# A change to a kernel

A Trainium2 kernel in raw Bass. Each change is traced through the code before it is run; then its result is given, and at the end why.

## The inputs

From the reference program:

~~~python
kernel_name = 'mk_decoder_postln_d2_seqx_r8_2e1848'
~~~

The reference program's inputs, by name, type and shape:

~~~text
x: float32 [4, 512, 128]
ctx_1024: float32 [4, 32, 128]
mask_1x1xSxS2_if1: int32 [1, 1, 512, 32]
L0_attn_W_in: float32 [512, 128]
L0_attn_conv_w: float32 [256, 1, 4]
L0_attn_conv_b: float32 [256]
L0_attn_W_x: float32 [129, 256]
L0_attn_A_log: float32 [64]
L0_attn_D: float32 [256]
L0_attn_W_out: float32 [128, 256]
L0_xattn_conv_w: float32 [4, 128, 128]
L0_xattn_conv_b: float32 [128]
L0_ffn_w_gate: float32 [512, 128]
L0_ffn_w_up: float32 [512, 128]
L0_ffn_w_down: float32 [128, 512]
L1_attn_W_key: float32 [128, 128]
L1_attn_W_query: float32 [128, 128]
L1_attn_W_value: float32 [128, 128]
L1_attn_W_proj: float32 [128, 128]
L1_xattn_wq: float32 [128, 128]
L1_xattn_bq: float32 [128]
L1_xattn_wk: float32 [128, 128]
L1_xattn_bk: float32 [128]
L1_xattn_wv: float32 [128, 128]
L1_xattn_bv: float32 [128]
L1_xattn_wo: float32 [128, 128]
L1_xattn_bo: float32 [128]
L1_ffn_shared_w1: float32 [512, 128]
L1_ffn_shared_w2: float32 [128, 512]
L1_ffn_experts_w1: float32 [8, 512, 128]
L1_ffn_experts_w2: float32 [8, 128, 512]
L1_ffn_gate_w: float32 [8, 128]
~~~

## The kernel

This version passes the check below. Parts that the changes do not touch are left out, as marked.

~~~python
from contextlib import ExitStack
import numpy as np
import concourse.bass as bass
from concourse import mybir
ALU = mybir.AluOpType
ACT = mybir.ActivationFunctionType
AX = mybir.AxisListType
F32 = mybir.dt.float32
BF16 = mybir.dt.bfloat16
I32 = mybir.dt.int32
B, T, D = 4, 512, 128
P = 128
NT = T // P
DI = 2 * D
NC = DI // P
DS = 64
TAPS = 4
NLEV = 8
CTX = 32
COMP = 8
KEEP = 256
FF = 512
FC = FF // P
H, HD = 16, 8
NPAIR = H // 2
HG = 8
PARTS = 6
NE = 8
SLICES = NE + 1
EPS = 1e-5
MAGIC = 1.5 * 2.0 ** 23
NEG = -1e30
PRODUCTS = [(0, 0), (0, 1), (1, 0), (0, 2), (2, 0), (1, 1)]
LEVELS_A = [64, 16, 4]
LEVELS_B = [32, 8, 2, 1]
SCORE_SCALE = (1.0 / D) * HD ** -0.5
FRONT_LINKS = 45
BACK_LINKS = 25
E_SLOTS = 11
SLOTS = E_SLOTS + SLICES * FC
ATT_UNITS = H + 2
KEY_TILES = ((0,), (1, 3), (2,))
FRONT_AT = [8, 11, 12, 13, 14, 15, 16, 17] + [ATT_UNITS + slot for slot in
                                     [0, 1, 2, 3, 4, 6, 7, 8, 12, 13, 14, 16, 17, 18, 20, 23, 25] + list(range(34, 34 + HG)) + [45]]
CROSS_SCALE = HD ** -0.5
PROJ_SCALE = 1.0 / D
def decoder(nc, a, out):
    with ExitStack() as ctx:
        def sb(name, shape, dt=F32):
            return ctx.enter_context(nc.sbuf_tensor(name, shape, dt))
        def sem(name):
            return ctx.enter_context(nc.semaphore(name))
        names = {}
        def resident(name, dt=F32):
            names[name] = sb("s_" + name, list(a[name].shape), dt)
            return names[name]
        def share(name, size):
            region = sb(name, [P, size])
            def view(at, shape, dt=F32):
                n = int(np.prod(shape)) // (1 if dt == F32 else 2)
                flat = region[:, at:at + n]
                if dt != F32:
                    flat = flat.bitcast(dt)
                dims = [f"d{i}" for i in range(len(shape))]
                if len(shape) == 1:
                    return flat
                return flat.rearrange(f"p ({' '.join(dims)}) -> p {' '.join(dims)}",
                                      **{d: v for d, v in zip(dims[1:], shape[1:])})
            return view
        one = share("region1", 5120)
        two = share("region2", 3072)
# ... lines 72 to 88 left out
        ident = resident("ident")
        identb = resident("identb", BF16)
        ones = resident("ones")
        cconv = resident("cconv")
# ... lines 93 to 96 left out
        w_q = resident("w_q")
        w_k = resident("w_k")
        w_v = resident("w_v")
        w_p = resident("w_p")
        tri_q = resident("tri_q", BF16)
        tri_k = resident("tri_k", BF16)
        pick = resident("pick", BF16)
        c_q = resident("c_q")
        c_k = resident("c_k")
        c_v = resident("c_v")
        c_o = resident("c_o")
        rows = resident("rows")
        hmask = resident("hmask")
        vmask = resident("vmask")
        mask = resident("mask", I32)
        experts = sb("experts", [P, 3, 2 * FF])
        wgate = resident("wgate")
        before = resident("before")
# ... lines 115 to 166 left out
        dsc = sb("dsc", [P, NT])
        part = [[two(256 * (3 * s + i), [T], BF16) for i in range(3)] for s in range(2)]
        rest = [two(1536 + 512 * s, [T]) for s in range(2)]
        stack = [sb(f"stack{s}", [P, NPAIR, T], BF16) for s in "kq"]
        smax = sb("smax", [P, 2, NT, HG])
        srest = sb("srest", [P, 2, NT, HG])
        sparts = sb("sparts", [P, 2, NT, 3, HG], BF16)
        mT = sb("mT", [3 * HG, 2, T], BF16)
        prob = three(0, [2, 3, T])
        rden = four(2048, [T])
        att = sb("att", [P, T])
        ctx4 = sb("ctx4", [P, 4, CTX])
        kcol = sb("kcol", [P, CTX])
# ... lines 180 to 199 left out
        bank = [ctx.enter_context(nc.psum_tensor(f"bank{i}", [P, 512], F32)) for i in range(8)]
        def tiles(t, n=P):
            return t.rearrange("p (a n) -> p a n", n=n)
# ... lines 203 to 207 left out
        pool_early = sem("pool_early")
# ... lines 209 to 265 left out
        v_sb = sem("v_sb")
# ... lines 267 to 272 left out
        s_max = sem("s_max")
        mp_ready = sem("mp_ready")
        mT_ps = sem("mT_ps")
        mT_sb = sem("mT_sb")
# ... lines 277 to 301 left out
        gsub_ready = sem("gsub_ready")
        gexp_ready = sem("gexp_ready")
        h_ps = sem("h_ps")
        h_act = sem("h_act")
        e_ps = sem("e_ps")
        e_added = sem("e_added")
        cp_scaled = sem("cp_scaled")
        x_loaded = sem("x_loaded")
        tok_loaded = sem("tok_loaded")
        e_loaded = [sem(f"e_loaded{n}") for n in range(3)]
        stored = sem("stored")
        block = ctx.enter_context(nc.Block())
        order = ["w_in", "conv_w", "chan", "w_bb", "w_cc", "w_bdt", "alog", "lev_a", "lev_b", "suf", "ident",
                 "lmask", "w_out", "ctxT", "ones", "cconv", "cols", "wg", "wu", "wd", "identb", "w_q", "w_k",
                 "w_v", "w_p", "tri_q", "tri_k", "pick", "c_q", "c_k", "c_v", "c_o", "rows", "hmask", "vmask", "mask",
                 "wgate", "before"]
        late = order[order.index("w_q"):]
        assert sorted(order + ["xT", "xtok", "w12"]) == sorted(a)
        def arrived(engine, *which):
            for n in which:
                engine.wait_ge(loaded[n], 16)
        def halves(engine, attention, back, front):
            for n in range(len(FRONT_AT)):
                front(0, n)
            with engine.Fori(0, B - 1) as b:
                for unit in range(ATT_UNITS + SLOTS):
                    if unit < ATT_UNITS:
                        attention(b, unit)
                    else:
                        back(b, unit - ATT_UNITS)
                    for n, at in enumerate(FRONT_AT):
                        if at == unit:
                            front(b + 1, n)
            for unit in range(ATT_UNITS):
                attention(B - 1, unit)
            for slot in range(SLOTS):
                back(B - 1, slot)
        @block.sync
        def _(sp):
            sp.dma_start(xT[:], a["xT"][0]).then_inc(x_loaded, 16)
            sp.dma_start(xtok[:], a["xtok"][0]).then_inc(tok_loaded, 16)
            for n in order:
                sp.dma_start(names[n][:], a[n]).then_inc(loaded_late if n in late else loaded[n], 16)
            for e in range(3):
                sp.dma_start(experts[:, e], a["w12"][e]).then_inc(e_loaded[e], 16)
            def attention(b, unit):
                if unit == 0 and not isinstance(b, int):
                    sp.dma_start(xT[:], a["xT"][b + 1]).then_inc(x_loaded, 16)
                    sp.dma_start(xtok[:], a["xtok"][b + 1]).then_inc(tok_loaded, 16)
            def front(i, n):
                if n == 24:
                    for k, ready in enumerate((part0, part1, part2)):
                        for s in range(2):
                            sp.wait_ge(ready, 2 * i + (s + 1))
                            for g, which in enumerate(PRODUCTS):
                                if which[s] == k:
                                    for par in range(2):
                                        base = 64 * par + HD * g
                                        sp.dma_start(stack[s][base:base + HD, :, :],
                                                     part[s][k][64 * par:64 * par + 64, :]).then_inc(stacked, 16)
            def back(b, slot):
                if slot == SLOTS - 1:
                    sp.wait_ge(x_ready[5], NT * b + NT)
                    sp.dma_start(out[b], xs[5][:]).then_inc(stored, 16)
            halves(sp, attention, back, front)
            sp.wait_ge(stored, 16 * (B + 1))
        @block.gpsimd
        def _(pool):
            pool.memset(minus_half[:], -0.5).then_inc(pool_early, 1)
            pool.memset(xin[:, :, 0:TAPS - 1], 0.0).then_inc(pool_early, 1)
            pool.memset(vpad[:], 0.0).then_inc(pool_early, 1)
            pool.wait_ge(pool_early, 3)
            for h in range(H):
                lo = 64 + HD * (h % HG)
                pool.memset(vpad[:, :, h, lo:lo + HD], 1.0).then_inc(pool_early, 1)
            pool.memset(sparts[:], 0.0).then_inc(stored, 16)
            pool.wait_ge(stored, 16)
            def rstd_of(half, pass_, k):
                pool.wait_ge(var_ready[half], 3 * pass_ + k)
                pool.tensor_tensor(rstd[half][:], var[half][:], minus_half[:], ALU.pow).then_inc(rstd_ready[half], 1)
            def attention(b, unit):
                if unit == H + 1:
                    rstd_of(1, b, 1)
            def front(i, n):
                if n in (4, 5):
                    if n == 4:
                        pool.wait_ge(b_ready, i + 1)
                    for t in (2 * (n - 4), 2 * (n - 4) + 1):
                        pool.wait_ge(dec_ready, NT * i + (t + 1))
                        pool.tensor_tensor(bt[:, t], dec[:, t],
                                           bs[:, None, t * P:(t + 1) * P].broadcast_to([P, 4, P]),
                                           ALU.mult).then_inc(bt_ready, 1)
                if n in (8, 9, 10, 11):
                    t = n - 8
                    if t == 0:
                        pool.wait_ge(z_act, 2 * i + 2)
                    pool.wait_ge(ya_ready, NT * i + (t + 1))
                    pool.tensor_tensor(ya[:, :, t * P:(t + 1) * P], ya[:, :, t * P:(t + 1) * P],
                                       zs[:, :, t * P:(t + 1) * P], ALU.mult).then_inc(yg_ready, 1)
                if n == 12:
                    rstd_of(0, i, 1)
                if n == 15:
                    rstd_of(0, i, 2)
                if 17 <= n < 20:
                    for t in ((0, 1), (2,), (3,))[n - 17]:
                        pool.wait_ge(hq_magic, NT * i + (t + 1))
                        pool.sem_inc(pool_passed)
                        pool.tensor_scalar(hq[:, t], hid[:, t], MAGIC, None, ALU.subtract).then_inc(hq_ready, 1)
                if n == 22:
                    rstd_of(0, i, 3)
                if n == 24:
                    for s in range(2):
                        pool.wait_ge(rest0, 2 * i + (s + 1))
                        pool.sem_inc(pool_passed)
                        pool.tensor_copy(part[s][1][:], rest[s][:]).then_inc(part1, 1)
                        pool.wait_ge(part1, 2 * i + (s + 1))
                        pool.tensor_tensor(part[s][2][:], rest[s][:], part[s][1][:], ALU.subtract).then_inc(part2, 1)
            def back(b, slot):
                if slot == 1:
                    pool.wait_ge(x_ready[3], NT * b + NT)
                    pool.tensor_tensor(x4b[:], xs[3][:], rows[:, None, 1].broadcast_to([P, NT, D]),
                                       ALU.add).then_inc(x4b_ready, 1)
                if slot == 3:
                    for t in range(NT):
                        pool.wait_ge(cs_kept, NT * b + (t + 1))
                        pool.tensor_tensor(pc[:, t], pc[:, t], mfill[:, None, t].broadcast_to([P, H, CTX]),
                                           ALU.add).then_inc(cs_full, 1)
                if slot == 4:
                    for t in range(NT):
                        pool.wait_ge(cs_max, NT * b + (t + 1))
                        pool.tensor_tensor(pc[:, t], pc[:, t], cmax[:, t, :, None].broadcast_to([P, H, CTX]),
                                           ALU.subtract).then_inc(cs_sub, 1)
                if slot == 8:
                    rstd_of(1, b, 2)
                if slot == SLOTS - 1:
                    rstd_of(1, b, 3)
            halves(pool, attention, back, front)
        @block.scalar
        def _(act):
            def do(out_, in_, func, **kw):
                return nc.scalar.activation(out_, in_, func, **kw)
# ... lines 443 to 445 left out
            act.wait_ge(pool_early, 2)
            def turn_maxima(b, hg):
                act.wait_ge(mT_ps, 2 * b + (hg + 1))
                do(mT[:, hg], bank[2][0:3 * HG].bitcast(BF16)[:, 0:T], ACT.Copy).then_inc(mT_sb, 1)
            def attention(b, h):
                if h < H:
                    if h >= 2:
                        act.wait_ge(pv_done, H * b + (h - 1))
                    for j, n in enumerate((512, 512, 256)):
                        act.wait_ge(st_ps, 3 * H * b + (3 * h + j + 1))
                        do(prob[:, h % 2, j, 0:n], bank[4 + (3 * h + j) % 2][:, 0:n], ACT.Exp,
                           scale=SCORE_SCALE).then_inc(prob_ready, 1)
                if h == HG - 1:
                    turn_maxima(b, 1)
# ... lines 460 to 534 left out
            def back(b, slot):
                if slot == 1:
                    act.wait_ge(xT_ps[3], b + 1)
                    do(turned_b[:], bank[5][:], ACT.Copy).then_inc(xT_sb[3], 1)
                if slot == 2:
                    act.wait_ge(cq_ps, b + 1)
                    do(qT[:], bank[6][:], ACT.Identity, bias=cols[:, 1:2]).then_inc(cq_sb, 1)
                if slot == 4:
                    for t in range(NT):
                        act.wait_ge(cs_sub, NT * b + (t + 1))
                        do(pc[:, t], pc[:, t], ACT.Exp).then_inc(cp_ready, 1)
                if slot == 6:
                    for t in range(NT):
                        act.wait_ge(cpT_ps, NT * b + (t + 1))
                        do(pT[:, :, t * P:(t + 1) * P], tiles(bank[4 + t]), ACT.Copy).then_inc(cpT_sb, 1)
                if slot == 9:
                    act.wait_ge(xT_ps[4], b + 1)
                    do(turned_b[:], bank[7][:], ACT.Copy).then_inc(xT_sb[4], 1)
                if slot == 7:
                    act.wait_ge(co_ps, b + 1)
                    do(att[:], bank[4][:], ACT.Copy).then_inc(co_ready, 1)
                if slot == 10:
                    silu(b, 0, 0)
                    silu(b, 0, 1)
                if slot == E_SLOTS + 3:
                    act.wait_ge(gsub_ready, b + 1)
                    do(gexp[:], glog[:], ACT.Exp).then_inc(gexp_ready, 1)
                if slot >= E_SLOTS:
                    e, t = divmod(slot - E_SLOTS, FC)
                    if e == 0 and t == 0:
                        silu(b, 0, 2)
                        silu(b, 0, 3)
                    if e + 1 < SLICES:
                        silu(b, e + 1, t)
                    if t == 1 and e > 0:
                        next_slice(b, e - 1)
                if slot == SLOTS - 1:
                    next_slice(b, SLICES - 1)
            def next_slice(b, e):
                if not isinstance(b, int) or e + 3 < SLICES:
                    act.wait_ge(e_ps, SLICES * b + (e + 1))
                    act.dma_start(experts[:, e % 3], a["w12"][(e + 3) % SLICES]).then_inc(e_loaded[e % 3], 16)
            def silu(b, e, c):
                act.wait_ge(h_ps, SLICES * FC * b + (e * FC + c + 1))
                if e >= 2:
                    act.wait_ge(e_ps, SLICES * b + (e - 1))
                do(act_h[:, e % 2, c], bank[4 + c % 2][:], ACT.Silu).then_inc(h_act, 1)
            halves(act, attention, back, front)
        @block.vector
        def _(dve):
            V = nc.vector
            step = [0]
            def link(instruction):
                instruction.then_inc(early, 1)
                step[0] += 1
                dve.wait_ge(early, step[0])
# ... lines 591 to 613 left out
            def front_chain(i, instruction):
                instruction.then_inc(front_link, 1)
                links["front"] += 1
                dve.wait_ge(front_link, FRONT_LINKS * i + links["front"])
            def back_chain(b, instruction):
                instruction.then_inc(back_link, 1)
                links["back"] += 1
                dve.wait_ge(back_link, BACK_LINKS * b + links["back"])
            def norm(half, chain, pass_, k):
                rows_in = (res, res_b)[half]
                for t in range(NT):
                    last = V.bn_stats(stats[half][:, t], rows_in[:, t])
                chain(pass_, last)
                dve.sem_inc(dve_passed)
                for t in range(NT):
                    last = V.bn_aggr(mv[half][:, t], stats[half][:, t])
                chain(pass_, last)
                V.tensor_scalar(var[half][:], mv[half][:, :, 1], EPS, None, ALU.add).then_inc(var_ready[half], 1)
                dve.wait_ge(rstd_ready[half], 3 * pass_ + (k - 3 * half))
                if k == 4:
                    dve.wait_ge(stored, 16 * pass_ + 16)
                for t in range(NT):
                    V.tensor_scalar(xs[k - 1][:, t], rows_in[:, t], mv[half][:, t, 0:1], rstd[half][:, t:t + 1],
                                    ALU.subtract, ALU.mult).then_inc(x_ready[k - 1], 1)
            def row_maxima(b, h):
                hg, hl = divmod(h, HG)
                for j, (ta, tb) in enumerate(((3, None), (2, 0), (1, None))):
                    n = 3 * h + j
                    dve.wait_ge(s_ps, 3 * H * b + (n + 1))
                    src = bank[n % 2]
                    last = V.tensor_reduce(smax[:, hg, ta, hl:hl + 1], src[:, 0:(ta + 1) * P], AX.X, ALU.max)
                    if tb is not None:
                        last = V.tensor_reduce(smax[:, hg, tb, hl:hl + 1], src[:, 384:512], AX.X, ALU.max)
                    last.then_inc(s_max, 1)
            def split_maxima(chain, b, hg):
                dve.wait_ge(s_max, 3 * H * b + 3 * HG * (hg + 1))
                chain(b, V.tensor_copy(sparts[:, hg, :, 0], smax[:, hg]))
                chain(b, V.tensor_tensor(srest[:, hg], smax[:, hg], sparts[:, hg, :, 0], ALU.subtract))
                chain(b, V.tensor_copy(sparts[:, hg, :, 1], srest[:, hg]))
                V.tensor_tensor(sparts[:, hg, :, 2], srest[:, hg], sparts[:, hg, :, 1],
                                ALU.subtract).then_inc(mp_ready, 1)
            def attended(b, hg):
                dve.wait_ge(pv_done, H * b + HG * (hg + 1))
                if hg:
                    dve.wait_ge(att_ready, 2 * b + hg)
                back_chain(b, V.reciprocal(rden[0:64], bank[6 + hg][64:128]))
                V.tensor_tensor(att[64 * hg:64 * hg + 64], bank[6 + hg][0:64], rden[0:64],
                                ALU.mult).then_inc(att_ready, 1)
            def attention(b, h):
                if h == 0:
                    links["back"] = 0
                if h < HG:
                    row_maxima(b, HG + h)
                if h == HG - 1:
                    split_maxima(back_chain, b, 1)
                if h == HG + 1:
                    attended(b, 0)
                if h == H:
                    attended(b, 1)
                if h == H + 1:
                    dve.wait_ge(proj_ps, b + 1)
                    back_chain(b, V.scalar_tensor_tensor(out=res_b[:], in0=tiles(bank[4]), scalar=PROJ_SCALE,
                                                         in1=xs[2][:], op0=ALU.mult, op1=ALU.add))
                    norm(1, back_chain, b, 4)
            def decayed(i, t):
                dve.wait_ge(dec_ready, NT * i + (t + 1))
                front_chain(i, V.tensor_copy(last_dec[:, t:t + 1], dec[0:DS, t, 3, P - 1:P]))
                dve.wait_ge(bt_ready, NT * i + (t + 1))
                V.tensor_tensor(dec[:, t], dec[:, t], cs[:, None, t * P:(t + 1) * P].broadcast_to([P, 4, P]),
                                ALU.mult).then_inc(ct_ready, 1)
            def state(i, t):
                dve.wait_ge(hp_ready, 3 * i + (t + 1))
                if t == 0:
                    V.tensor_copy(hst[:, 0], bank[3][0:DS, 0:DI]).then_inc(h_ready, 1)
                else:
                    dve.wait_ge(h_ready, 3 * i + t)
                    V.scalar_tensor_tensor(out=hst[:, t], in0=hst[:, t - 1], scalar=last_dec[:, t:t + 1],
                                           in1=bank[3][0:DS, 0:DI], op0=ALU.mult, op1=ALU.add).then_inc(h_ready, 1)
            def mixing(i, t):
                dve.wait_ge(lev_ready, NT * i + (t + 1))
                if t > 0:
                    dve.wait_ge(mix_ready, NT * i + t)
                V.tensor_tensor(mm[:, 0:4], tiles(bank[0]), lmask[:, 0:4], ALU.mult)
                V.tensor_tensor(mm[:, 4:8], tiles(bank[1]), lmask[:, 4:8], ALU.mult).then_inc(masked, 1)
                dve.wait_ge(masked, NT * i + (t + 1))
                V.tensor_reduce(mix[:, t], mm[:].rearrange("p l n -> p n l"), AX.X, ALU.add).then_inc(mix_ready, 1)
            def skip(i, t):
                dve.wait_ge(y_ready, NT * i + (t + 1))
                for c in range(NC):
                    last = V.scalar_tensor_tensor(out=ya[:, c, t * P:(t + 1) * P], in0=xc[:, c, t * P:(t + 1) * P],
                                                  scalar=chan[:, c, 1:2], in1=bank[2][:, c * P:(c + 1) * P],
                                                  op0=ALU.mult, op1=ALU.add)
                last.then_inc(ya_ready, 1)
            def hidden(i, t):
                dve.wait_ge(g_act, NT * i + (t + 1))
                V.scalar_tensor_tensor(out=hid[:, t], in0=bank[2 if t % 2 == 0 else 0][:], scalar=gsc[:, t, 1:2],
                                       in1=gact[:, t % 2], op0=ALU.mult, op1=ALU.mult).then_inc(hid_ready, 1)
                dve.wait_ge(hid_ready, NT * i + (t + 1))
                front_chain(i, V.tensor_reduce(hmax[:, t:t + 1], hid[:, t], AX.X, ALU.max, apply_absolute_value=True))
                front_chain(i, V.tensor_scalar(hmax[:, t:t + 1], hmax[:, t:t + 1], 1e-5, None, ALU.max))
                front_chain(i, V.reciprocal(hinv[:, t:t + 1], hmax[:, t:t + 1]))
                front_chain(i, V.tensor_scalar(hinv[:, t:t + 1], hinv[:, t:t + 1], 127.0, None, ALU.mult))
                V.tensor_scalar(hid[:, t], hid[:, t], hinv[:, t:t + 1], MAGIC, ALU.mult, ALU.add).then_inc(hq_magic, 1)
            def front(i, n):
# ... lines 718 to 739 left out
                if n == 2:
                    dve.wait_ge(ln_dt, i + 1)
                    V.scalar_tensor_tensor(out=dts[:, 3], in0=btok[:, :, DS], scalar=0.0, in1=dts[:, 2],
                                           op0=ALU.max, op1=ALU.add).then_inc(dt_ready, 1)
                    dve.wait_ge(dt_ready, i + 1)
                    for t in range(NT):
# ... lines 746 to 777 left out
                if n == 15:
# ... lines 779 to 789 left out
                    front_chain(i, last)
                    V.tensor_scalar(xq[:], xqf[:], MAGIC, None, ALU.subtract).then_inc(xq_ready, 1)
                    V.tensor_scalar(gsc[:, :, 0], amax[:], wscale[:, 0:1], 1.0 / 127.0, ALU.mult, ALU.mult)
                    V.tensor_scalar(gsc[:, :, 1], amax[:], wscale[:, 1:2], 1.0 / 127.0, ALU.mult,
                                    ALU.mult).then_inc(gsc_ready, 1)
                    dve.wait_ge(kcol_ready, i + 1)
                    V.tensor_tensor(kblk[:], kcol[:, None].broadcast_to([P, H, CTX]),
                                    hmask[:, :, None].broadcast_to([P, H, CTX]), ALU.mult).then_inc(kv_blk, 1)
                    dve.wait_ge(ckv_ps, 2 * i + 2)
                    front_chain(i, V.tensor_tensor(vrow[:], bank[3][:, 0:D], rows[:, 0], ALU.add))
                    V.tensor_tensor(vblk[:], vrow[:, None].broadcast_to([P, 4, D]), vmask[:], ALU.mult).then_inc(kv_blk, 1)
                    dve.wait_ge(gsc_ready, i + 1)
                if 17 <= n < 20:
# ... lines 803 to 813 left out
                if n == 24:
                    for s in range(2):
                        dve.wait_ge(part0, 2 * i + (s + 1))
                        V.tensor_tensor(rest[s][:], bank[1 + s][:], part[s][0][:], ALU.subtract).then_inc(rest0, 1)
                    dve.wait_ge(v_ps, i + 1)
                    for hg in range(2):
                        for t in range(NT):
                            last = V.tensor_copy(diagonal(vpad, t, hg), bank[3][:, t * P + hg * 64:t * P + hg * 64 + 64]
                                                 .rearrange("p (h d) -> p h d", d=HD))
                    last.then_inc(v_sb, 1)
                if 25 <= n < 25 + HG:
                    row_maxima(i, n - 25)
# ... lines 826 to 828 left out
            def back(b, slot):
# ... lines 830 to 834 left out
                if slot == 4:
                    for t in range(NT):
                        dve.wait_ge(cs_full, NT * b + (t + 1))
                        V.tensor_reduce(cmax[:, t], pc[:, t], AX.X, ALU.max).then_inc(cs_max, 1)
                if slot == 5:
                    for t in range(NT):
# ... lines 841 to 855 left out
                if slot == E_SLOTS + 2:
# ... lines 857 to 870 left out
                    V.tensor_tensor(glog[:], glog[:], gtop[:, :, None].broadcast_to([P, NT, NE]),
                                    ALU.subtract).then_inc(gsub_ready, 1)
                if slot == E_SLOTS + 4:
                    dve.wait_ge(gexp_ready, b + 1)
# ... lines 875 to 880 left out
                if slot >= E_SLOTS and sub == FC - 1:
                    dve.wait_ge(e_ps, SLICES * b + (e + 1))
                    src = bank[6 + e % 2]
                    if e == 0:
                        V.tensor_tensor(moe[:], tiles(src), xs[4][:], ALU.add).then_inc(e_added, 1)
                    else:
                        dve.wait_ge(e_added, SLICES * b + e)
# ... lines 888 to 899 left out
        def _(pe):
# ... lines 901 to 903 left out
            mmul(bank[7][:, 0:3], ones[:], wabs[:], start=True, stop=True).then_inc(pe_early, 1)
            arrived(pe, "w_in", "w_bb", "w_cc", "w_bdt", "lev_a", "lev_b", "suf", "ident", "w_out", "cconv", "identb")
            pe.wait_ge(loaded_late, 16 * len(late))
            pe.wait_ge(pool_early, 3 + H)
            def turn(pass_, k, bk):
                for t in range(NT):
                    pe.wait_ge(x_ready[k - 1], NT * pass_ + (t + 1))
                    last = nc.tensor.transpose(bank[bk][:, t * P:(t + 1) * P], xs[k - 1][:, t], ident[:])
                last.then_inc(xT_ps[k - 1], 1)
            def at(h):
                return slice(64 * (h % 2), 64 * (h % 2) + PARTS * HD)
            def scores(b, h, j):
                n = 3 * h + j
                if n >= 2:
                    pe.wait_ge(s_max, 3 * H * b + (n - 1))
                for i, t in enumerate(((3,), (2, 0), (1,))[j]):
                    lo, w = 384 * i, (t + 1) * P
                    dst = bank[n % 2]
                    mmul(dst[:, lo:lo + w], stack[1][at(h), h // 2, t * P:(t + 1) * P],
                         stack[0][at(h), h // 2, 0:w], start=True, stop=False)
                    last = mmul(dst[:, lo + w - P:lo + w], identb[:], tri_q[:], start=False, stop=True)
                last.then_inc(s_ps, 1)
            def maxima(b, hg):
                pe.wait_ge(mp_ready, 2 * b + (hg + 1))
                for t in range(NT):
                    last = nc.tensor.transpose(bank[2][0:3 * HG].bitcast(BF16)[:, t * P:(t + 1) * P],
                                               sparts[:, hg, t].rearrange("p a h -> p (a h)"), identb[:])
                last.then_inc(mT_ps, 1)
            def turned_scores(b, h, j):
                if h % HG == 0 and j == 0:
                    pe.wait_ge(mT_sb, 2 * b + (h // HG + 1))
                n = 3 * h + j
                if n >= 2:
                    pe.wait_ge(prob_ready, 3 * H * b + (n - 1))
                dst = bank[4 + n % 2]
                for i, t in enumerate(KEY_TILES[j]):
                    lo, w = 384 * i, T - t * P
                    mmul(dst[:, lo:lo + w], stack[0][at(h), h // 2, t * P:(t + 1) * P],
                         stack[1][at(h), h // 2, t * P:T], start=True, stop=False)
                    mmul(dst[:, lo:lo + w], pick[:, h % HG], mT[:, h // HG, t * P:T], start=False, stop=False)
                    last = mmul(dst[:, lo:lo + P], identb[:], tri_k[:], start=False, stop=True)
                last.then_inc(st_ps, 1)
            def weigh(b, h, j):
                dst = bank[6 + h // HG]
                pe.wait_ge(prob_ready, 3 * H * b + (3 * h + j + 1))
                for i, t in enumerate(KEY_TILES[j]):
                    last = mmul(dst[:, t * P:T], vpad[:, t, h], prob[:, h % 2, j, 384 * i:384 * i + T - t * P],
                                start=h % HG == 0 and t == 0, stop=h % HG == HG - 1 and t == 2)
                if j == 2:
                    last.then_inc(pv_done, 1)
            def attention(b, h):
                if h == 0:
                    pe.wait_ge(v_sb, b + 1)
                for j in range(3):
                    if h < H:
                        turned_scores(b, h, j)
                    if h < HG:
                        scores(b, HG + h, j)
                    if 0 < h <= H:
                        weigh(b, h - 1, j)
                if h == HG - 1:
                    maxima(b, 1)
                if h == H + 1:
                    pe.wait_ge(att_ready, 2 * b + 2)
                    for t in range(NT):
                        last = mmul(bank[4][:, t * P:(t + 1) * P], att[:, t * P:(t + 1) * P], w_p[:],
                                    start=True, stop=True)
                    last.then_inc(proj_ps, 1)
            def decays(i, t):
                pe.wait_ge(dta_ready, NT * i + (t + 1))
                if t >= 2:
                    pe.wait_ge(dec_ready, NT * i + (t - 1))
                mmul(bank[1 + t % 2][0:64], dta[:, t, 0:DS], lev_a[:].rearrange("p l n -> p (l n)"),
                     start=True, stop=True)
                mmul(bank[1 + t % 2][64:128], dta[:, t, DS:2 * DS], lev_b[:].rearrange("p l n -> p (l n)"),
                     start=True, stop=True).then_inc(gdec_ready, 1)
# ... lines 980 to 994 left out
            def carry(i, t):
                if t == 0:
                    pe.wait_ge(bsuf_ready, i + 1)
                else:
                    pe.wait_ge(h_ready, 3 * i + t)
                mmul(bank[3][0:DS, 0:DI], bsuf[:, t], xdt[:, t], start=True, stop=True).then_inc(hp_ready, 1)
            def outputs(i, t):
                pe.wait_ge(mix_ready, NT * i + (t + 1))
                if t > 0:
                    pe.wait_ge(h_ready, 3 * i + t)
                    pe.wait_ge(ya_ready, NT * i + t)
                for c in range(NC):
                    dst = bank[2][:, c * P:(c + 1) * P]
                    last = mmul(dst, xdt[:, t, c * P:(c + 1) * P], mix[:, t], start=True, stop=t == 0)
                    if t > 0:
                        last = mmul(dst, hst[:, t - 1, c * P:(c + 1) * P], dec[0:64, t, 3], start=False, stop=True)
                last.then_inc(y_ready, 1)
            def front(i, n):
                if n == 0:
                    pe.wait_ge(x_loaded, 16 * i + 16)
                    for c in range(2 * NC):
                        mmul(bank[c][:], w_in[:, c * P:(c + 1) * P], xT[:], start=True, stop=True).then_inc(xz_ready, 1)
                if n == 1:
                    pe.wait_ge(xc_ready, 2 * i + 2)
                    for k, w in enumerate((w_bb, w_cc)):
                        for c in range(NC):
                            last = mmul(bank[k][:], w[:, c], xc[:, c], start=c == 0, stop=c == NC - 1)
                        last.then_inc(bc_ready, 1)
# ... lines 1023 to 1027 left out
                if n in (1, 2):
                    if n == 2:
                        pe.wait_ge(b_ready, i + 1)
                    for t in (2 * (n - 1), 2 * (n - 1) + 1):
                        for c in range(NC):
                            lo = (t % 2) * DI + c * P
                            last = nc.tensor.transpose(bank[3 if n == 1 else 0][:, lo:lo + P],
                                                       xc[:, c, t * P:(t + 1) * P], ident[:])
# ... lines 1036 to 1082 left out
                if n == 15:
# ... lines 1084 to 1087 left out
                    pe.wait_ge(ctx_ready, i + 1)
                    mmul(bank[1][:, 0:CTX], c_k[:], ctx4[:, 0], start=True, stop=True).then_inc(ckv_ps, 1)
                    mmul(bank[3][:, 0:D], ctx4[:].rearrange("p a k -> p (a k)"), c_v[:],
                         start=True, stop=True).then_inc(ckv_ps, 1)
# ... lines 1092 to 1126 left out
                if n == 24:
# ... lines 1128 to 1130 left out
                    for t in range(NT):
                        last = mmul(bank[3][:, t * P:(t + 1) * P], turned[:, t * P:(t + 1) * P], w_v[:],
                                    start=True, stop=True)
                    last.then_inc(v_ps, 1)
                if 25 <= n < 25 + HG:
                    if n == 25:
                        pe.wait_ge(stacked, 16 * 2 * 2 * PARTS * i + 16 * 2 * 2 * PARTS)
                    for j in range(3):
                        scores(i, n - 25, j)
                if n == 25 + HG:
                    maxima(i, 0)
            def expand(b, e, c):
                n = e * FC + c
                if c == 0:
                    pe.wait_ge(e_loaded[e % 3], 16 * 3 * b + 16 * (e // 3 + 1))
                if n >= 2:
                    pe.wait_ge(h_act, SLICES * FC * b + (n - 1))
                mmul(bank[4 + n % 2][:], experts[:, e % 3, c * P:(c + 1) * P], turned_b[:],
                     start=True, stop=True).then_inc(h_ps, 1)
            def back(b, slot):
                if slot == 1:
                    turn(b, 4, 5)
                if slot == 2:
                    pe.wait_ge(xT_sb[3], b + 1)
                    mmul(bank[6][:], c_q[:], turned_b[:], start=True, stop=True).then_inc(cq_ps, 1)
                if slot == 3:
                    pe.wait_ge(cq_sb, b + 1)
                    pe.wait_ge(kv_blk, 2 * b + 2)
                    for t in range(NT):
                        mmul(bank[4 + t][:], qT[:, t * P:(t + 1) * P], kblk[:].rearrange("p h k -> p (h k)"),
                             start=True, stop=True).then_inc(cs_ps, 1)
                if slot == 6:
                    for t in range(NT):
                        pe.wait_ge(cp_scaled, NT * b + (t + 1))
                        for c in range(4):
                            last = nc.tensor.transpose(bank[4 + t][:, c * P:(c + 1) * P],
                                                       pc_flat[:, t, c * P:(c + 1) * P], ident[:])
                        last.then_inc(cpT_ps, 1)
                if slot == 7:
                    pe.wait_ge(cpT_sb, NT * b + NT)
                    for c in range(4):
                        last = mmul(bank[4][:], vblk[:, c], pT[:, c], start=c == 0, stop=c == 3)
                    last.then_inc(co_ps, 1)
                if slot == 8:
                    pe.wait_ge(co_ready, b + 1)
                    for t in range(NT):
                        last = mmul(bank[6][:, t * P:(t + 1) * P], att[:, t * P:(t + 1) * P], c_o[:],
                                    start=True, stop=True)
                    last.then_inc(cproj_ps, 1)
                if slot == 9:
                    turn(b, 5, 7)
                if slot == 10:
                    pe.wait_ge(xT_sb[4], b + 1)
                    for t in range(NT):
                        last = mmul(bank[6][:, t * NE:(t + 1) * NE], turned_b[:, t * P:(t + 1) * P], wgate[:],
                                    start=True, stop=True)
                    last.then_inc(gate_ps, 1)
                    expand(b, 0, 0)
                    expand(b, 0, 1)
                if slot >= E_SLOTS:
                    e, t = divmod(slot - E_SLOTS, FC)
                    if e == 0 and t == 0:
                        expand(b, 0, 2)
                        expand(b, 0, 3)
                        pe.wait_ge(glog_ready, b + 1)
                    if e + 1 < SLICES:
                        expand(b, e + 1, t)
                    if e >= 2 and t == 0:
                        pe.wait_ge(e_added, SLICES * b + (e - 1))
                    for c in range(FC):
                        if t == 0:
                            pe.wait_ge(h_act, SLICES * FC * b + (e * FC + c + 1))
                        last = mmul(bank[6 + e % 2][:, t * P:(t + 1) * P], act_h[:, e % 2, c, t * P:(t + 1) * P],
                                    experts[:, e % 3, FF + c * P:FF + (c + 1) * P], start=c == 0, stop=c == FC - 1)
                    if t == FC - 1:
                        last.then_inc(e_ps, 1)
                    if slot == SLOTS - 1:
                        pe.wait_ge(e_added, SLICES * b + SLICES)
            halves(pe, attention, back, front)
def diagonal(vpad, t, hg):
    flat = vpad[:, t, hg * HG:(hg + 1) * HG].rearrange("p h c -> p (h c)")
    return bass.AP(tensor=flat.tensor, offset=flat.offset, ap=[list(flat.ap[0]), [P + HD, HG], [1, HD]])
def shape_constants():
    bf = np.dtype("bfloat16")
    f = np.float32
    j = np.arange(P)[:, None]
    t = np.arange(P)[None, :]
    def between(half):
        mid = t // (2 * half) * (2 * half) + half
        return np.where(t >= mid, (j >= mid) & (j <= t), (j > t) & (j < mid)).astype(f)
    def pairs(half):
        same = j // (2 * half) == t // (2 * half)
        return (same & (j % (2 * half) < half) & (t % (2 * half) >= half)).astype(f)
    eye = np.eye(P, dtype=f)
    head = np.arange(P) // HD
    pick = np.zeros((3 * HG, HG, P), f)
    for r in range(3 * HG):
        pick[r, r % HG] = -1.0
    vm = (4 * np.arange(4)[None, :, None] + (np.arange(P) // CTX)[:, None, None] == head[None, None, :]).astype(f)
    e = np.arange(NE)
    return {
        "lev_a": np.stack([between(h) for h in LEVELS_A] + [(j <= t).astype(f)], 1),
        "lev_b": np.stack([between(h) for h in LEVELS_B], 1),
        "suf": (j > t).astype(f),
        "lmask": np.stack([pairs(h) for h in LEVELS_A] + [eye] + [pairs(h) for h in LEVELS_B], 1).astype(bf),
        "ident": eye, "identb": eye.astype(bf), "ones": np.ones((P, P), f),
        "tri_q": np.where(t > j, NEG, 0.0).astype(bf), "tri_k": np.where(j > t, NEG, 0.0).astype(bf),
        "pick": pick.astype(bf),
        "hmask": (head[:, None] == np.arange(H)[None, :]).astype(f),
        "vmask": vm,
        "before": np.broadcast_to((e[None, :] < e[:, None]).astype(f).reshape(1, NE * NE), (P, NE * NE)),
    }
def kernel(**x):
    import concourse.bacc as bacc
    from concourse.bass_utils import run_bass_kernel_spmd
    x = {k: np.asarray(v) for k, v in x.items()}
    def chunks(w):
        return w.reshape(-1, P, w.shape[-1]).transpose(1, 0, 2)
    wx = x["L0_attn_W_x"].T
    wb, wc, wdt = wx[:, :DS], wx[:, DS:2 * DS], wx[:, 2 * DS:]
    perm = np.arange(D).reshape(NPAIR, 2, HD).transpose(1, 2, 0).reshape(-1)
    w1 = np.concatenate([x["L1_ffn_shared_w1"][None], x["L1_ffn_experts_w1"]])
    w2 = np.concatenate([x["L1_ffn_shared_w2"][None], x["L1_ffn_experts_w2"]])
# ... lines 1254 to 1280 left out
    for name, v in arrays.items():
        v = np.ascontiguousarray(v)
        given["in_" + name] = v
        aps[name] = nc.dram_tensor("in_" + name, v.shape, mybir.dt.from_np(v.dtype), kind="ExternalInput").ap()
    out = nc.dram_tensor("out_0", (B, P, NT, D), F32, kind="ExternalOutput").ap()
# ... lines 1286 to 1289 left out
~~~

## The check

Each version is built for the chip and then run in the instruction-level simulator with its race detector on. The run must end, and the outputs must be finite and agree with the reference within bounds. A version can fail by a data race, a semaphore race, a deadlock, NaN or inf, wrong values, a read of memory that it has not written, or a refusal by the build. The simulator fills memory that was never written with NaN and refuses most reads of bytes that still belong to an earlier tile. The race detector takes semaphore waits and drains, with what follows from them, as order. Queue order serves between TensorE's matmuls and transposes, except in the row-tile case below; on another engine it does not order a compute instruction's write after an earlier compute instruction's read, whatever the distance. It also counts as data races, when nothing orders them, two engines on one PSUM bank and 32-partition quadrant, reads included; two matmuls from different row tiles of one tiling mode into one bank and quadrant; and two Pool instructions in which different Q7 cores both read or both write the same 16 partitions, the cores being counted from each operand's start partition. A wait on an engine's compute instruction covers its earlier compute instructions. Most reads of SBUF or PSUM bytes last written under another tensor's name are refused, padding included.

## Change 1, to the kernel above

~~~diff
--- before.py
+++ after.py
@@ -39,9 +39,10 @@
 E_SLOTS = 11
 SLOTS = E_SLOTS + SLICES * FC
 ATT_UNITS = H + 2
+SCORE_BANKS = (0, 1, 3)
 KEY_TILES = ((0,), (1, 3), (2,))
-FRONT_AT = [8, 11, 12, 13, 14, 15, 16, 17] + [ATT_UNITS + slot for slot in
-                                     [0, 1, 2, 3, 4, 6, 7, 8, 12, 13, 14, 16, 17, 18, 20, 23, 25] + list(range(34, 34 + HG)) + [45]]
+FRONT_AT = [7, 11, 12, 13, 14, 15, 16, 17] + [ATT_UNITS + slot for slot in
+                                     [0, 1, 2, 3, 4, 6, 7, 8, 12, 13, 14, 16, 17, 18, 20, 23, 25] + list(range(34, 34 + HG)) + [43]]
 CROSS_SCALE = HD ** -0.5
 PROJ_SCALE = 1.0 / D
 def decoder(nc, a, out):
@@ -100,7 +101,6 @@
         w_p = resident("w_p")
         tri_q = resident("tri_q", BF16)
         tri_k = resident("tri_k", BF16)
-        pick = resident("pick", BF16)
         c_q = resident("c_q")
         c_k = resident("c_k")
         c_v = resident("c_v")
@@ -170,7 +170,7 @@
         stack = [sb(f"stack{s}", [P, NPAIR, T], BF16) for s in "kq"]
         smax = sb("smax", [P, 2, NT, HG])
         srest = sb("srest", [P, 2, NT, HG])
-        sparts = sb("sparts", [P, 2, NT, 3, HG], BF16)
+        sparts = sb("sparts", [P, 2, NT, 2, 3, HG // 2], BF16)
         mT = sb("mT", [3 * HG, 2, T], BF16)
         prob = three(0, [2, 3, T])
         rden = four(2048, [T])
@@ -305,6 +305,8 @@
         h_act = sem("h_act")
         e_ps = sem("e_ps")
         e_added = sem("e_added")
+        appended = sem("appended")
+        minus_ones = sem("minus_ones")
         cp_scaled = sem("cp_scaled")
         x_loaded = sem("x_loaded")
         tok_loaded = sem("tok_loaded")
@@ -313,7 +315,7 @@
         block = ctx.enter_context(nc.Block())
         order = ["w_in", "conv_w", "chan", "w_bb", "w_cc", "w_bdt", "alog", "lev_a", "lev_b", "suf", "ident",
                  "lmask", "w_out", "ctxT", "ones", "cconv", "cols", "wg", "wu", "wd", "identb", "w_q", "w_k",
-                 "w_v", "w_p", "tri_q", "tri_k", "pick", "c_q", "c_k", "c_v", "c_o", "rows", "hmask", "vmask", "mask",
+                 "w_v", "w_p", "tri_q", "tri_k", "c_q", "c_k", "c_v", "c_o", "rows", "hmask", "vmask", "mask",
                  "wgate", "before"]
         late = order[order.index("w_q"):]
         assert sorted(order + ["xT", "xtok", "w12"]) == sorted(a)
@@ -344,12 +346,21 @@
                 sp.dma_start(names[n][:], a[n]).then_inc(loaded_late if n in late else loaded[n], 16)
             for e in range(3):
                 sp.dma_start(experts[:, e], a["w12"][e]).then_inc(e_loaded[e], 16)
+            def append_maxima(b, hg):
+                sp.wait_ge(mT_sb, 2 * b + (hg + 1))
+                for par in range(2):
+                    base = 64 * par + PARTS * HD
+                    sp.dma_start(stack[1][base:base + 3, hg * HG // 2:(hg + 1) * HG // 2, :],
+                                 mT[12 * par:12 * par + 12, hg, :]).then_inc(appended, 16)
             def attention(b, unit):
+                if unit == HG - 1:
+                    append_maxima(b, 1)
                 if unit == 0 and not isinstance(b, int):
                     sp.dma_start(xT[:], a["xT"][b + 1]).then_inc(x_loaded, 16)
                     sp.dma_start(xtok[:], a["xtok"][b + 1]).then_inc(tok_loaded, 16)
             def front(i, n):
                 if n == 24:
+                    sp.wait_ge(minus_ones, 1)
                     for k, ready in enumerate((part0, part1, part2)):
                         for s in range(2):
                             sp.wait_ge(ready, 2 * i + (s + 1))
@@ -359,6 +370,8 @@
                                         base = 64 * par + HD * g
                                         sp.dma_start(stack[s][base:base + HD, :, :],
                                                      part[s][k][64 * par:64 * par + 64, :]).then_inc(stacked, 16)
+                if n == 25 + HG:
+                    append_maxima(i, 0)
             def back(b, slot):
                 if slot == SLOTS - 1:
                     sp.wait_ge(x_ready[5], NT * b + NT)
@@ -374,6 +387,7 @@
             for h in range(H):
                 lo = 64 + HD * (h % HG)
                 pool.memset(vpad[:, :, h, lo:lo + HD], 1.0).then_inc(pool_early, 1)
+            pool.memset(stack[0][:], -1.0).then_inc(minus_ones, 1)
             pool.memset(sparts[:], 0.0).then_inc(stored, 16)
             pool.wait_ge(stored, 16)
             def rstd_of(half, pass_, k):
@@ -637,20 +651,22 @@
                                     ALU.subtract, ALU.mult).then_inc(x_ready[k - 1], 1)
             def row_maxima(b, h):
                 hg, hl = divmod(h, HG)
+                at = hl % 2 * (HG // 2) + hl // 2
                 for j, (ta, tb) in enumerate(((3, None), (2, 0), (1, None))):
                     n = 3 * h + j
                     dve.wait_ge(s_ps, 3 * H * b + (n + 1))
-                    src = bank[n % 2]
-                    last = V.tensor_reduce(smax[:, hg, ta, hl:hl + 1], src[:, 0:(ta + 1) * P], AX.X, ALU.max)
+                    src = bank[SCORE_BANKS[n % 3]]
+                    last = V.tensor_reduce(smax[:, hg, ta, at:at + 1], src[:, 0:(ta + 1) * P], AX.X, ALU.max)
                     if tb is not None:
-                        last = V.tensor_reduce(smax[:, hg, tb, hl:hl + 1], src[:, 384:512], AX.X, ALU.max)
+                        last = V.tensor_reduce(smax[:, hg, tb, at:at + 1], src[:, 384:512], AX.X, ALU.max)
                     last.then_inc(s_max, 1)
             def split_maxima(chain, b, hg):
                 dve.wait_ge(s_max, 3 * H * b + 3 * HG * (hg + 1))
-                chain(b, V.tensor_copy(sparts[:, hg, :, 0], smax[:, hg]))
-                chain(b, V.tensor_tensor(srest[:, hg], smax[:, hg], sparts[:, hg, :, 0], ALU.subtract))
-                chain(b, V.tensor_copy(sparts[:, hg, :, 1], srest[:, hg]))
-                V.tensor_tensor(sparts[:, hg, :, 2], srest[:, hg], sparts[:, hg, :, 1],
+                whole, rest_of = (r[:, hg].rearrange("p t (r a) -> p t r a", r=2) for r in (smax, srest))
+                chain(b, V.tensor_copy(sparts[:, hg, :, :, 0], whole))
+                chain(b, V.tensor_tensor(rest_of, whole, sparts[:, hg, :, :, 0], ALU.subtract))
+                chain(b, V.tensor_copy(sparts[:, hg, :, :, 1], rest_of))
+                V.tensor_tensor(sparts[:, hg, :, :, 2], rest_of, sparts[:, hg, :, :, 1],
                                 ALU.subtract).then_inc(mp_ready, 1)
             def attended(b, hg):
                 dve.wait_ge(pv_done, H * b + HG * (hg + 1))
@@ -910,15 +926,15 @@
                     pe.wait_ge(x_ready[k - 1], NT * pass_ + (t + 1))
                     last = nc.tensor.transpose(bank[bk][:, t * P:(t + 1) * P], xs[k - 1][:, t], ident[:])
                 last.then_inc(xT_ps[k - 1], 1)
-            def at(h):
-                return slice(64 * (h % 2), 64 * (h % 2) + PARTS * HD)
+            def at(h, extra=0):
+                return slice(64 * (h % 2), 64 * (h % 2) + PARTS * HD + extra)
             def scores(b, h, j):
                 n = 3 * h + j
-                if n >= 2:
-                    pe.wait_ge(s_max, 3 * H * b + (n - 1))
+                if n >= 3:
+                    pe.wait_ge(s_max, 3 * H * b + (n - 2))
                 for i, t in enumerate(((3,), (2, 0), (1,))[j]):
                     lo, w = 384 * i, (t + 1) * P
-                    dst = bank[n % 2]
+                    dst = bank[SCORE_BANKS[n % 3]]
                     mmul(dst[:, lo:lo + w], stack[1][at(h), h // 2, t * P:(t + 1) * P],
                          stack[0][at(h), h // 2, 0:w], start=True, stop=False)
                     last = mmul(dst[:, lo + w - P:lo + w], identb[:], tri_q[:], start=False, stop=True)
@@ -927,20 +943,19 @@
                 pe.wait_ge(mp_ready, 2 * b + (hg + 1))
                 for t in range(NT):
                     last = nc.tensor.transpose(bank[2][0:3 * HG].bitcast(BF16)[:, t * P:(t + 1) * P],
-                                               sparts[:, hg, t].rearrange("p a h -> p (a h)"), identb[:])
+                                               sparts[:, hg, t].rearrange("p r s a -> p (r s a)"), identb[:])
                 last.then_inc(mT_ps, 1)
             def turned_scores(b, h, j):
                 if h % HG == 0 and j == 0:
-                    pe.wait_ge(mT_sb, 2 * b + (h // HG + 1))
+                    pe.wait_ge(appended, 16 * 2 * 2 * b + 16 * 2 * (h // HG + 1))
                 n = 3 * h + j
                 if n >= 2:
                     pe.wait_ge(prob_ready, 3 * H * b + (n - 1))
                 dst = bank[4 + n % 2]
                 for i, t in enumerate(KEY_TILES[j]):
                     lo, w = 384 * i, T - t * P
-                    mmul(dst[:, lo:lo + w], stack[0][at(h), h // 2, t * P:(t + 1) * P],
-                         stack[1][at(h), h // 2, t * P:T], start=True, stop=False)
-                    mmul(dst[:, lo:lo + w], pick[:, h % HG], mT[:, h // HG, t * P:T], start=False, stop=False)
+                    mmul(dst[:, lo:lo + w], stack[0][at(h, 3), h // 2, t * P:(t + 1) * P],
+                         stack[1][at(h, 3), h // 2, t * P:T], start=True, stop=False)
                     last = mmul(dst[:, lo:lo + P], identb[:], tri_k[:], start=False, stop=True)
                 last.then_inc(st_ps, 1)
             def weigh(b, h, j):
@@ -1013,6 +1028,8 @@
                 if n == 0:
                     pe.wait_ge(x_loaded, 16 * i + 16)
                     for c in range(2 * NC):
+                        if c == 2 and not isinstance(i, int):
+                            pe.wait_ge(mT_sb, 2 * i)
                         mmul(bank[c][:], w_in[:, c * P:(c + 1) * P], xT[:], start=True, stop=True).then_inc(xz_ready, 1)
                 if n == 1:
                     pe.wait_ge(xc_ready, 2 * i + 2)
@@ -1134,6 +1151,7 @@
                     last.then_inc(v_ps, 1)
                 if 25 <= n < 25 + HG:
                     if n == 25:
+                        pe.wait_ge(v_sb, i + 1)
                         pe.wait_ge(stacked, 16 * 2 * 2 * PARTS * i + 16 * 2 * 2 * PARTS)
                     for j in range(3):
                         scores(i, n - 25, j)
@@ -1223,9 +1241,6 @@
         return (same & (j % (2 * half) < half) & (t % (2 * half) >= half)).astype(f)
     eye = np.eye(P, dtype=f)
     head = np.arange(P) // HD
-    pick = np.zeros((3 * HG, HG, P), f)
-    for r in range(3 * HG):
-        pick[r, r % HG] = -1.0
     vm = (4 * np.arange(4)[None, :, None] + (np.arange(P) // CTX)[:, None, None] == head[None, None, :]).astype(f)
     e = np.arange(NE)
     return {
@@ -1235,7 +1250,6 @@
         "lmask": np.stack([pairs(h) for h in LEVELS_A] + [eye] + [pairs(h) for h in LEVELS_B], 1).astype(bf),
         "ident": eye, "identb": eye.astype(bf), "ones": np.ones((P, P), f),
         "tri_q": np.where(t > j, NEG, 0.0).astype(bf), "tri_k": np.where(j > t, NEG, 0.0).astype(bf),
-        "pick": pick.astype(bf),
         "hmask": (head[:, None] == np.arange(H)[None, :]).astype(f),
         "vmask": vm,
         "before": np.broadcast_to((e[None, :] < e[:, None]).astype(f).reshape(1, NE * NE), (P, NE * NE)),
~~~

### Trace

1. The diff, in order.
 - `SCORE_BANKS = (0, 1, 3)` is new. `FRONT_AT` moves entry 0 from unit 8 to 7 and its last entry from slot 45 to 43.
 - `pick` leaves SBUF, `order` and `shape_constants`.
 - `sparts` becomes [P, 2, 4, 2, 3, 4] BF16.
 - Semaphores `appended` and `minus_ones` are added.
 - SP gets `append_maxima` (mT to stack[1] rows 48-50 and 112-114), called at unit 7 and at n = 33, and a wait on `minus_ones` at n = 24.
 - Pool fills stack[0] with -1.0.
 - DVE changes the bank, the smax column and the views of `split_maxima`.
 - PE: `at(h, extra)`, three score banks, a new transpose view, a wait on `appended`, 51 contraction rows without the pick matmul, a wait on `mT_sb` before c == 2 of n = 0, and a wait on `v_sb` at n = 25.

2. Does the schedule still name the right parts? Entries: 8 + 17 + 8 + 1 = 34, so n = 33 = 25 + HG is the last. SLOTS = 11 + 36 = 47, so slot 43 exists. The last `row_maxima` of the first half runs at slot 41 (n = 32), so n = 33 at slot 43 still follows it on each engine.

3. Row layout. `"p r s a -> p (r s a)"` puts row 12r + 4s + a into mT. The head hl goes to smax column `hl % 2 * 4 + hl // 2`, so r = hl % 2 and a = hl // 2. For hl = 5: column 6, r = 1, a = 2. The DMA takes rows 12..23 for par 1: part s and pair a go to partition 112 + s, pair 4hg + a. Head 8hg + 5 reads pair (8hg + 5)//2 = 4hg + 2 at partitions 64..114. That agrees. Element counts: 3*4*512 on one side, 12*512 on the other. The kept DMA has the same unequal form, 8*8*512 from 64*512, in the same row-major order.

4. Are the -1 rows written and kept? `pool.memset(stack[0][:], -1.0)` covers everything; the `stacked` DMAs write bases 64*par + 8g with g up to 5, rows 0-47 and 64-111. Rows 48-50 and 112-114 keep -1, exact in bf16. SP waits `minus_ones` before its first stack DMA, and PE waits `stacked`, so the memset precedes both the overwrites and the reads. The factor equals the old pick entry; stack[0] is k, stationary, and stack[1] supplies the maxima as moving rows. The product adds minus the sum of the three parts.

5. Is stack[1] filled before it is read? `turned_scores(0, 0, 0)` waits `appended` >= 32, which is both DMAs of `append_maxima(0, 0)` from the prologue's n = 33; pairs 0..3 have their extra rows. h = 8 waits 64, the second two. For b = 2 the values are 160 and 192. Row scores use `at(h)` without extra and never touch these rows.

6. Can `appended` be satisfied by the wrong DMA? The hg = 1 DMAs need `mT_sb` 2b + 2, which follows `maxima(b, 1)` on PE at unit 7, after PE's wait for 64b + 32 at unit 0. The next pass's hg = 0 DMAs need `maxima(b+1, 0)`, after PE's wait for 64b + 64 at unit 8. Each wait therefore counts exactly its own full increments. Partial engine counts cannot mislead it, since 32 requires both DMAs complete; this matches the Trainium skill on why a DMA increments by 16.

7. Overwrites. The append for the next pass writes pairs last read by `turned_scores(b, 0..7)`; it follows `mT_ps` of PE transposes queued later, and a wait covers earlier PE instructions. ACT's rewrite of mT must follow the DMA's read: DMA to `appended`, to PE's wait, to later transposes, to `mT_ps`, to ACT. That chain holds for both halves. Bank 2 at `maxima(b, 1)`: the old direct wait on `mT_sb` is gone, yet `appended` came after SP's wait on `mT_sb`, so ACT's read is still ordered.

8. Score banks. n % 3 = j, so j = 0, 1, 2 use 0, 1, 3 on both PE and DVE. For n = 3 PE waits `s_max` 1, meaning n = 0 is reduced; for n = 24, 22; for n = 47, 45, meaning n = 44 in bank 3. Is bank 3 free at n = 2? It held the v projection, read by DVE into vpad; `pe.wait_ge(v_sb, i + 1)` orders that. Banks 0 and 1 at n = 0, 1: bank 1 is read by `rest[s]`, then `rest0`, part1, SP and `stacked`; bank 0's n = 24 lines are left out on PE. Printed `back` uses banks 4-7 and attention, its scores apart, uses 4-7 and 2, so bank 3 has no other printed user meanwhile.

9. The early front: at unit 7 PE runs `maxima(b, 1)` and then n = 0 into banks 0..3. `mp_ready` 2b + 2 follows `s_max` 48(b+1), so DVE has finished banks 0, 1 and 3. Bank 2 may still be read by ACT. The added `pe.wait_ge(mT_sb, 2 * i)` with i = b + 1 is 2b + 2, exactly ACT's second copy. i = 0 is an int and skips it, where no copy has occurred. Closed.

10. Cycles? At unit 7: PE scores, DVE split, PE maxima, ACT `turn_maxima`, PE c == 2, SP append, and then PE's unit 8. Each arrow points forward in every queue. At slot 43 SP waits for ACT's copy, preceding in that pass only the store at slot 46; nothing before the copy needs that store. The bodies of DVE and ACT n = 33 are left out. `minus_ones` has no predecessor beyond Pool's early memsets.

11. Operands. K = 51 at base 0 or 64 stays within a 64-row tile as 48 did, so the row tiles are unchanged; consecutive heads' row tiles in one bank are separated by the `s_max` or `prob_ready` waits. In `split_maxima`, `sparts[:, hg, :, :, 0]` has steps 24, 12, 1 over counts 4, 2, 4; `whole` has 8, 4, 1. These are three free dims, where the Trainium skill gives tensor_tensor 3-D patterns, and (t r) also merges here as 24 = 2*12. The chain still has three links, so the link totals stand. The last subtract reads `srest` and parts after those links.

12. Removal of `pick`: `late` is recomputed, so PE's `16 * len(late)` drops with it. SBUF shrinks. sparts holds 192 values per partition before and after.

13. Forecast: no fault was found. The riskiest access is the bank 2 write of the next front at unit 7, beside ACT's mT copy; `pe.wait_ge(mT_sb, 2 * i)` closes it, as `v_sb` does bank 3. Left-out lines of the early front leave some doubt. The version is expected to pass.

Verdict before the run: it passes the check (chance of passing: 83 in 100).

### Result

The version passed the check.

## Why change 1 passed

A near version failed with a data race:

~~~text
RaceCondition: Serialization hazard (Pool instruction with Q7 core 2 writing SBUF partitions 32-47 then Pool instruction with Q7 core 0 writing SBUF partitions 32-47): the earlier instruction is Pool instruction #23 and engine Pool is only synchronized with Pool instructions through #7 when the current instruction issues; two Q7 cores both reading, or both writing, the same 16 SBUF partitions at the same time can corrupt data and hang the Pool engine (seen on trn2 hardware). Make the Pool engine wait for the earlier instruction's completion before it issues the current one.
Earlier instruction:
[cut]
~~~

From that version to this one:

~~~diff
--- before.py
+++ after.py
@@ -361,5 +361,5 @@
             def front(i, n):
                 if n == 24:
-                    sp.wait_ge(minus_ones, 2)
+                    sp.wait_ge(minus_ones, 1)
                     for k, ready in enumerate((part0, part1, part2)):
                         for s in range(2):
@@ -388,6 +388,5 @@
                 lo = 64 + HD * (h % HG)
                 pool.memset(vpad[:, :, h, lo:lo + HD], 1.0).then_inc(pool_early, 1)
-            for par in range(2):
-                pool.memset(stack[0][64 * par + 32:64 * par + 64], -1.0).then_inc(minus_ones, 1)
+            pool.memset(stack[0][:], -1.0).then_inc(minus_ones, 1)
             pool.memset(sparts[:], 0.0).then_inc(stored, 16)
             pool.wait_ge(stored, 16)
~~~

The place that could most easily have broken is Pool's added fill of `stack[0]`. It sits directly behind the 16 memsets `pool.memset(vpad[:, :, h, lo:lo + HD], 1.0)`, and Pool waits on none of those: its last wait is `pool.wait_ge(pool_early, 3)`, ahead of the loop.

The check's stated rule decides, and the message repeats it: two Pool instructions may not have different Q7 cores writing the same 16 partitions unless ordered, the cores being counted from each operand's start partition. The buffers need not overlap. The Trainium skill's GPSIMD page likewise says that consecutive Pool instructions are no barrier between Q7 cores.

The near version filled `stack[0][64 * par + 32:64 * par + 64]`. At par = 0 that operand starts at partition 32, so core 0 writes 32-47. The message has core 2 writing 32-47 in instruction #23, with Pool synchronized only through #7. That earlier instruction is likely the last `vpad` memset: 23 - 7 = 16, the length of the loop. Its record is cut.

`pool.memset(stack[0][:], -1.0)` starts at partition 0, as `vpad[:, ...]` and `sparts[:]` do. Core 2 writes 32-47 in all of them, so no different Q7 cores write the same 16 partitions, and the buffers do not overlap. The wider fill costs nothing in correctness: the `stacked` DMAs overwrite rows 0-47 and 64-111 only after `sp.wait_ge(minus_ones, 1)`.

The trace in hindsight. The forecast was right. Steps 3 to 9 carried it: row layout, the -1 rows, the `appended` counts, the three score banks and the bank 2 wait all recount correctly. Step 4 ordered the new memset against SP's DMAs and PE's reads, but never asked which Q7 cores write it beside the unwaited `vpad` memsets; step 11 checked TensorE and VectorE operands only. The risk shown by the near run was therefore left open. Steps 8 and 10 leaned on left-out lines (PE's part of n = 24; the DVE and ACT bodies at n = 33). The pass settles those doubts for the simulator: no race on bank 0, no deadlock. A run on a chip: not run.

To carry over. When a change adds a Pool instruction behind others that Pool has not waited for, compare the operands' start partitions: a slice that starts at another partition gives the same 16 partitions to another Q7 core, even in an unrelated buffer.
